# A change to a kernel

A Trainium2 kernel in raw Bass for eight cores. Each change is traced through the code before it is run; then its result is given, and at the end why.

## The inputs

From the reference program:

~~~python
kernel_name = 'mk_seq_preln_d1_jaxref_r8_e5c564'
~~~

The reference program's inputs, by name, type and shape, before any split over the cores:

~~~text
L0_attn_hidden_states: float32 [4, 512, 512]
L0_attn_up_w: float32 [128, 512]
L0_attn_gate_w: float32 [128, 512]
L0_attn_local_point: float32 [128]
L0_attn_local_approx_output: float32 [512, 128]
L0_attn_fuse_weight: float32 [512, 128, 6]
L0_attn_discount_factor: float32 [6]
L0_attn_ffn_gate_w: float32 [1248, 512]
L0_attn_ffn_up_w: float32 [1248, 512]
L0_attn_ffn_down_w: float32 [512, 1248]
L0_ffn_qweight: int32 [512, 512]
L0_ffn_scales: float32 [8192, 1]
L0_ffn_zeros: float32 [8192, 1]
L0_ffn_bias: float32 [512]
~~~

## The kernel

This version passes the check below.

~~~python
import math
from contextlib import ExitStack
import concourse.bass as bass
from concourse import mybir
P = 128
ALU = mybir.AluOpType
ACT = mybir.ActivationFunctionType
F32 = mybir.dt.float32
F32R = mybir.dt.float32r
BF16 = mybir.dt.bfloat16
I32 = mybir.dt.int32
CORES = 8
THD = 2.5
GRAD_ORDER_MIN = 4
EPS = 1e-5
QGROUP = 32
GU_RAW_SLOTS = 7
THIRD_RAW_SLOTS = 6
GU_SLOTS = 3
DOWN_SLOTS = 4
H_SLOTS = 3
GU_BANKS = 4
DOWN_LAG = 2
BRANCH_STEP = 2
WARM_COLUMNS = 512
WARM_START, WARM_STATS, WARM_SCALE, WARM_NORM, WARM_TURN = 7, 2, 2, 1, 3
def block_kernel(nc, x, first, pairs, branch, thirds, q_w, q_scales, q_zeros, bias, out):
    T, H = x.shape
    TILES = T // P
    K = H // P
    GUW = 2 * H
    POINT, DISCOUNT = GUW, GUW + 1
    RAW_W = branch.shape[1]
    POWERS = RAW_W - DISCOUNT + 1
    PAIRS = pairs.shape[0] + first.shape[0] // 2 + 1
    STEPS = thirds.shape[0]
    FFN_CHUNKS = STEPS - 1
    LAST_CHUNK = FFN_CHUNKS - 1
    assert H == 512 and TILES == 2 and POWERS == 1 + 2 * (PAIRS - STEPS)
    def chunk_of(s):
        return None if s == BRANCH_STEP else s - (s > BRANCH_STEP)
    def step_of(f):
        return f + (f >= BRANCH_STEP)
    with ExitStack() as ctx:
        def sb(name, shape, dt):
            return ctx.enter_context(nc.sbuf_tensor(name, shape, dt))
        def bank(name):
            return ctx.enter_context(nc.psum_tensor(name, [P, 512], F32))
        def sem(name):
            return ctx.enter_context(nc.semaphore(name))
        X = sb("X", [P, TILES, H], F32)
        x_bias = sb("x_bias", [P, TILES, H], F32)
        xhat = sb("xhat", [P, TILES, H], F32)
        xT_hi = sb("xT_hi", [P, K, T], F32R)
        xT_lo = sb("xT_lo", [P, K, T], F32R)
        gu_raw = sb("gu_raw", [P, GU_RAW_SLOTS, RAW_W], F32)
        third_raw = sb("third_raw", [P, THIRD_RAW_SLOTS, H], F32)
        gu_w = sb("gu_w", [P, GU_SLOTS, 2, GUW], F32R)
        down_w = sb("down_w", [P, DOWN_SLOTS, 2, H], F32R)
        fuse_w = sb("fuse_w", [P, 2, POWERS, H], F32R)
        q_val = sb("q_val", [P, K, H], F32)
        q_zero = sb("q_zero", [P, H], F32)
        q_scale = sb("q_scale", [P, H], F32)
        q_split = sb("q_split", [P, 2, K, H], F32R)
        silu_gate = sb("silu_gate", [P, 2, T], F32)
        h = sb("h", [P, 2, T], F32)
        hT = sb("hT", [P, H_SLOTS, 2, T], F32R)
        power = sb("power", [P, POWERS, T], F32)
        kept = sb("kept", [P, T], F32)
        delta = sb("delta", [P, T], F32)
        abs_delta = sb("abs_delta", [P, T], F32)
        rT = sb("rT", [P, POWERS, 2, T], F32R)
        out_sb = sb("out_sb", [P, TILES, H], F32)
        bias_sb = sb("bias_sb", [P, H], F32)
        ident = sb("ident", [P, P], F32)
        warm = sb("warm", [P, P], BF16)
        x1_sum = sb("x1_sum", [P, TILES], F32)
        x1_mean = sb("x1_mean", [P, TILES], F32)
        bn = sb("bn", [P, 2 * TILES, 6], F32)
        mean_var = sb("mean_var", [P, 2 * TILES, 2], F32)
        var_eps = sb("var_eps", [P, 2 * TILES], F32)
        rstd = sb("rstd", [P, 2 * TILES], F32)
        minus_half = sb("minus_half", [P, 1], F32)
        lp = sb("lp", [P, 1], F32)
        minus_disc = sb("minus_disc", [P, POWERS - 1], F32)
        e_base = sb("e_base", [P, POWERS - 1], F32)
        coef = sb("coef", [P, POWERS - 1], F32)
        sum_bank = [bank(f"sum_bank{i}") for i in range(TILES)]
        turn_bank = [bank(f"turn_bank{i}") for i in range(TILES)]
        gu_bank = [bank(f"gu_bank{i}") for i in range(GU_BANKS)]
        FIRST = [(0, 0, K // 2, turn_bank[0]), (0, K // 2, K // 2, gu_bank[2]), (1, 0, K, turn_bank[1])]
        SECOND = [(0, 0, K, turn_bank[0]), (1, 0, K // 2, turn_bank[1]), (1, K // 2, K // 2, gu_bank[-1])]
        x_loaded = [sem(f"x_loaded{i}") for i in range(TILES)]
        point_copied = sem("point_copied")
        silu_set = sem("silu_set")
        bias_loaded = sem("bias_loaded")
        half_loaded = [sem(f"half_loaded{i}") for i in range(2)]
        gu_loaded = [sem(f"gu_loaded{i}") for i in range(GU_RAW_SLOTS)]
        third_loaded = [sem(f"third_loaded{i}") for i in range(THIRD_RAW_SLOTS)]
        q_loaded = sem("q_loaded")
        const_set = sem("const_set")
        warm_set = sem("warm_set")
        ident_ready = sem("ident_ready")
        bn_ready = sem("bn_ready")
        mean_ready = sem("mean_ready")
        var_eps_ready = sem("var_eps_ready")
        rstd_ready = sem("rstd_ready")
        xhat_ready = [sem(f"xhat_ready{n}") for n in range(2)]
        turned = [sem(f"turned{n}") for n in range(2)]
        xT_hi_ready = [[sem(f"xT_hi_ready{n}{p}") for p in range(len(turns))]
                       for n, turns in enumerate((FIRST, SECOND))]
        xT_lo_ready = [sem(f"xT_lo_ready{n}") for n in range(2)]
        minus_disc_ready = sem("minus_disc_ready")
        coef_ready = sem("coef_ready")
        gu_hi = sem("gu_hi")
        first_gu_lo = sem("first_gu_lo")
        gu_lo = sem("gu_lo")
        third_hi = sem("third_hi")
        third_lo = sem("third_lo")
        gu_done = sem("gu_done")
        silu_done = sem("silu_done")
        first_tile_done = sem("first_tile_done")
        first_silu_done = sem("first_silu_done")
        first_h_ready = sem("first_h_ready")
        first_h_turned = sem("first_h_turned")
        h_ready = sem("h_ready")
        h_hi = sem("h_hi")
        h_lo = sem("h_lo")
        down_done = sem("down_done")
        delta_ready = sem("delta_ready")
        abs_ready = sem("abs_ready")
        up_copied = sem("up_copied")
        power_ready = sem("power_ready")
        r_hi = sem("r_hi")
        r_lo = sem("r_lo")
        q_sub = sem("q_sub")
        q_mul = sem("q_mul")
        q_hi = sem("q_hi")
        q_lo = sem("q_lo")
        sum_done = sem("sum_done")
        x1_ready = sem("x1_ready")
        x1_mean_ready = sem("x1_mean_ready")
        bias_added = sem("bias_added")
        linear_done = sem("linear_done")
        out_ready = sem("out_ready")
        stored = sem("stored")
        def gu_hi_count(s, half=1):
            return 2 * s + half + 1 if s < 2 else s + 3
        def gu_lo_count(s, half=1):
            return half + 1 if s < 2 else s + 1
        first_bank = [gu_bank[0], sum_bank[1]]
        def power_count(m):
            return m if m <= GRAD_ORDER_MIN else m + 1
        def parts_with(i, k):
            return [p for p, (tile, k0, ks, _) in enumerate(SECOND) if tile == i and k0 <= k < k0 + ks]
        def token_tile(i):
            return slice(i * P, (i + 1) * P)
        Q_STEP = 10
        Q_HALF = K // 2
        POWERS_AT = {BRANCH_STEP + m: [m] for m in range(1, POWERS)}
        SPLITS_AT = {BRANCH_STEP + m + 2: [m] for m in range(POWERS)}
        HALF = H // 2
        OUT_PARTS = [(0, 0, H), (1, 0, HALF), (1, HALF, HALF)]
        block = ctx.enter_context(nc.Block())
        @block.sync
        def _(sp):
            def load_gu(i):
                slot = i % GU_RAW_SLOTS
                if i >= GU_RAW_SLOTS:
                    if i == GU_RAW_SLOTS:
                        sp.wait_ge(first_gu_lo, 2)
                    else:
                        sp.wait_ge(gu_lo, gu_lo_count(i - GU_RAW_SLOTS))
                    if i - GU_RAW_SLOTS == BRANCH_STEP:
                        sp.wait_ge(point_copied, 1)
                        sp.wait_ge(minus_disc_ready, 1)
                if i == BRANCH_STEP:
                    sp.dma_start(gu_raw[:, slot, :], branch[:, :]).then_inc(gu_loaded[slot], 16)
                else:
                    sp.dma_start(gu_raw[:, slot, 0:GUW], pairs[i - 2 - (i > BRANCH_STEP), :, :]) \
                        .then_inc(gu_loaded[slot], 16)
            def load_third(i):
                slot = i % THIRD_RAW_SLOTS
                if i >= THIRD_RAW_SLOTS:
                    sp.wait_ge(third_lo, i - THIRD_RAW_SLOTS + 1)
                sp.dma_start(third_raw[:, slot, :], thirds[i, :, :]).then_inc(third_loaded[slot], 16)
            def load_q():
                sp.dma_start(q_val[:, :, :].rearrange("p k n -> p (k n)").bitcast(I32), q_w[:, :]) \
                    .then_inc(q_loaded, 16)
                for dst, src in ((q_zero, q_zeros), (q_scale, q_scales)):
                    groups = src.shape[0]
                    sp.dma_start(dst[:, :], src.unsqueeze(1).to_broadcast([groups, P // groups, H])) \
                        .then_inc(q_loaded, 16)
            for i in range(TILES):
                sp.dma_start(X[:, i, :], x[i * P:(i + 1) * P, :]).then_inc(x_loaded[i], 16)
            for i in range(2):
                sp.dma_start(gu_raw[:, i, 0:H], first[2 * i, :, :]).then_inc(half_loaded[i], 16)
                sp.dma_start(gu_raw[:, i, H:GUW], first[2 * i + 1, :, :]).then_inc(gu_loaded[i], 16)
            for i in range(2, PAIRS):
                load_gu(i)
                if 0 <= i - 2 < STEPS:
                    load_third(i - 2)
            load_q()
            sp.dma_start(bias_sb[:, :], bias.unsqueeze(0).to_broadcast([P, H])).then_inc(bias_loaded, 16)
            for n, (i, c, w) in enumerate(OUT_PARTS):
                sp.wait_ge(out_ready, n + 1)
                sp.dma_start(out[i * P:(i + 1) * P, c:c + w], out_sb[:, i, c:c + w]).then_inc(stored, 16)
            sp.wait_ge(stored, 16 * len(OUT_PARTS))
        @block.gpsimd
        def _(pool):
            pool.memset(ident[:, :], 0.0).then_inc(const_set, 1)
            pool.memset(minus_half[:, :], -0.5).then_inc(const_set, 1)
            pool.memset(e_base[:, :], math.e).then_inc(const_set, 1)
            pool.wait_ge(const_set, 3)
            pool.affine_select(out=ident[:, :], in_=ident[:, :], compare_op=ALU.not_equal, fill=1.0,
                               base=0, pattern=[[-1, P]], channel_multiplier=1).then_inc(ident_ready, 1)
            def inv_std(n):
                pool.wait_ge(var_eps_ready, n + 1)
                pool.tensor_tensor(rstd[:, n:n + 1], var_eps[:, n:n + 1], minus_half[:, :], ALU.pow) \
                    .then_inc(rstd_ready, 1)
            for i in range(TILES):
                inv_std(i)
            pool.wait_ge(gu_loaded[BRANCH_STEP], 16)
            pool.tensor_copy(lp[:, :], gu_raw[:, BRANCH_STEP, POINT:DISCOUNT]).then_inc(point_copied, 1)
            pool.tensor_scalar(minus_disc[:, :], gu_raw[:, BRANCH_STEP, DISCOUNT:RAW_W], -1.0, None, ALU.mult) \
                .then_inc(minus_disc_ready, 1)
            pool.wait_ge(minus_disc_ready, 1)
            pool.tensor_tensor(coef[:, :], e_base[:, :], minus_disc[:, :], ALU.pow).then_inc(coef_ready, 1)
            pool.wait_ge(bias_loaded, 16)
            for i in range(TILES):
                inv_std(TILES + i)
                pool.wait_ge(x1_ready, i + 1)
                pool.tensor_tensor(x_bias[:, i, :], X[:, i, :], bias_sb[:, :], ALU.add) \
                    .then_inc(bias_added, 1)
        @block.scalar
        def _(act):
            def split_turned(n, p):
                i, k, ks, bank = (FIRST, SECOND)[n][p]
                act.wait_ge(turned[n], p + 1)
                act.activation(xT_hi[:, k:k + ks, token_tile(i)],
                               bank[:, 0:ks * P].rearrange("p (k n) -> p k n", k=ks), ACT.Copy) \
                    .then_inc(xT_hi_ready[n][p], 1)
            def half_gu_hi(i, half):
                act.wait_ge((half_loaded, gu_loaded)[half][i], 16)
                cols = slice(half * H, (half + 1) * H)
                act.activation(gu_w[:, i, 0, cols], gu_raw[:, i, cols], ACT.Copy).then_inc(gu_hi, 1)
            def split_gu(i):
                act.wait_ge(gu_loaded[i % GU_RAW_SLOTS], 16 * (i // GU_RAW_SLOTS + 1))
                if i < STEPS:
                    if i >= GU_SLOTS:
                        act.wait_ge(gu_done, i - GU_SLOTS + 1)
                    dst = gu_w[:, i % GU_SLOTS, 0, :]
                else:
                    m = 1 + 2 * (i - STEPS)
                    dst = fuse_w[:, 0, m:m + 2, :].rearrange("p m n -> p (m n)")
                act.activation(dst, gu_raw[:, i % GU_RAW_SLOTS, 0:GUW], ACT.Copy).then_inc(gu_hi, 1)
            def split_third(s):
                act.wait_ge(third_loaded[s % THIRD_RAW_SLOTS], 16 * (s // THIRD_RAW_SLOTS + 1))
                if s == BRANCH_STEP:
                    dst = fuse_w[:, 0, 0, :]
                else:
                    f = chunk_of(s)
                    dst = down_w[:, f % DOWN_SLOTS, 0, :]
                    if f >= DOWN_SLOTS:
                        act.wait_ge(down_done, f - DOWN_SLOTS + 1)
                act.activation(dst, third_raw[:, s % THIRD_RAW_SLOTS, :], ACT.Copy).then_inc(third_hi, 1)
            def first_silu():
                act.wait_ge(first_tile_done, 1)
                act.activation(silu_gate[:, 0, token_tile(0)], first_bank[0][:, 0:P], ACT.Silu) \
                    .then_inc(first_silu_done, 1)
                act.wait_ge(gu_done, 1)
                act.activation(silu_gate[:, 0, token_tile(1)], first_bank[1][:, 0:P], ACT.Silu) \
                    .then_inc(silu_done, 1)
            def silu(s):
                f = chunk_of(s)
                act.wait_ge(gu_done, s + 1)
                if f >= 2:
                    act.wait_ge(h_ready, f - 1)
                act.activation(silu_gate[:, f % 2, :], gu_bank[s % GU_BANKS][:, 0:T], ACT.Silu) \
                    .then_inc(silu_done, 1)
            def split_h(f):
                if f == 0:
                    act.wait_ge(first_h_turned, 1)
                    src = turn_bank[0][:, 0:T]
                else:
                    act.wait_ge(h_ready, f + 1)
                    src = h[:, f % 2, :]
                if f >= H_SLOTS:
                    act.wait_ge(down_done, f - H_SLOTS + 1)
                act.activation(hT[:, f % H_SLOTS, 0, :], src, ACT.Copy).then_inc(h_hi, 1)
            def split_power(m):
                if m == 0:
                    act.wait_ge(up_copied, 1)
                    act.activation(rT[:, 0, 0, :], power[:, 0, :], ACT.Copy).then_inc(r_hi, 1)
                else:
                    act.wait_ge(power_ready, power_count(m))
                    if m == 1:
                        act.wait_ge(coef_ready, 1)
                    act.activation(rT[:, m, 0, :], power[:, m, :], ACT.Copy, scale=coef[:, m - 1:m]) \
                        .then_inc(r_hi, 1)
            def split_q(half):
                act.wait_ge(q_mul, half + 1)
                ks = slice(half * Q_HALF, (half + 1) * Q_HALF)
                act.activation(q_split[:, 0, ks, :], q_val[:, ks, :], ACT.Copy).then_inc(q_hi, 1)
            act.wait_ge(warm_set, 1)
            act.activation(silu_gate[:, 0, 0:1], warm[:, 0:1], ACT.Silu).then_inc(silu_set, 1)
            split_turned(0, 0)
            half_gu_hi(0, 0)
            split_turned(0, 1)
            split_turned(0, 2)
            half_gu_hi(0, 1)
            for half in range(2):
                half_gu_hi(1, half)
            first_silu()
            for s in range(STEPS + 1):
                before = s - 1
                for m in SPLITS_AT.get(s, []):
                    split_power(m)
                if before == BRANCH_STEP:
                    act.wait_ge(delta_ready, 1)
                    act.activation(power[:, 0, :], gu_bank[BRANCH_STEP % GU_BANKS][:, 0:T], ACT.Copy) \
                        .then_inc(up_copied, 1)
                    act.activation(abs_delta[:, :], delta[:, :], ACT.Abs).then_inc(abs_ready, 1)
                elif before > 0:
                    silu(before)
                if before >= 0:
                    split_third(before)
                if before >= 0 and before != BRANCH_STEP:
                    split_h(chunk_of(before))
                if s + 2 < PAIRS:
                    split_gu(s + 2)
            for half in range(2):
                split_q(half)
            for p in range(len(SECOND)):
                split_turned(1, p)
        @block.tensor
        def _(pe):
            def product(ps, pairs, first, last):
                for j, (a, b) in enumerate(pairs):
                    mm = pe.matmul(ps, a, b, start=(first and j == 0), stop=(last and j == len(pairs) - 1))
                return mm
            def turn(n, p):
                i, k0, ks, bank = (FIRST, SECOND)[n][p]
                pe.wait_ge(xhat_ready[n], p + 1)
                for k in range(ks):
                    mm = pe.transpose(bank[:, k * P:(k + 1) * P], xhat[:, i, (k0 + k) * P:(k0 + k + 1) * P],
                                      ident[:, :])
                mm.then_inc(turned[n], 1)
            def warm_up(n, columns=WARM_COLUMNS):
                times = columns // P
                for _ in range(n):
                    pe.matmul(gu_bank[1][:, 0:columns].rearrange("p (j n) -> p j n", j=times), warm[:, :],
                              warm[:, :].unsqueeze(1).to_broadcast([P, times, P]), start=True, stop=True)
            def half_term(s, half, part, xT, first, last):
                for k in range(K):
                    col = half * H + k * P
                    mm = pe.matmul(gu_bank[s % GU_BANKS][:, half * T:(half + 1) * T], gu_w[:, s % GU_SLOTS, part, col:col + P], xT[:, k, :],
                                   start=(first and k == 0), stop=(last and k == K - 1))
                return mm
            def first_turns():
                pe.wait_ge(x_loaded[0], 16)
                warm_up(WARM_STATS)
                pe.wait_ge(mean_ready, 1)
                warm_up(WARM_SCALE)
                pe.wait_ge(rstd_ready, 1)
                warm_up(WARM_NORM)
                turn(0, 0)
                turn(0, 1)
                warm_up(WARM_TURN, WARM_COLUMNS // 2)
                turn(0, 2)
            def first_term(i, ks, part, xT, first=False, last=False):
                for k in ks:
                    mm = pe.matmul(first_bank[i][:, 0:2 * P], xT[:, k, token_tile(i)],
                                   gu_w[:, 0, part, 2 * k * P:2 * (k + 1) * P],
                                   start=(first and k == ks[0]), stop=(last and k == ks[-1]))
                return mm
            def first_gate_up():
                near, far = range(K // 2), range(K // 2, K)
                pe.wait_ge(xT_hi_ready[0][0], 1)
                pe.wait_ge(gu_hi, 1)
                first_term(0, near, 0, xT_hi, first=True)
                pe.wait_ge(xT_lo_ready[0], 1)
                first_term(0, near, 0, xT_lo)
                pe.wait_ge(first_gu_lo, 1)
                first_term(0, near, 1, xT_hi)
                pe.wait_ge(xT_hi_ready[0][2], 1)
                first_term(1, near, 0, xT_hi, first=True)
                first_term(1, near, 1, xT_hi)
                pe.wait_ge(xT_hi_ready[0][1], 1)
                pe.wait_ge(gu_hi, 2)
                first_term(0, far, 0, xT_hi)
                first_term(1, far, 0, xT_hi)
                pe.wait_ge(xT_lo_ready[0], 3)
                first_term(0, far, 0, xT_lo)
                first_term(1, near, 0, xT_lo)
                pe.wait_ge(first_gu_lo, 2)
                first_term(0, far, 1, xT_hi, last=True).then_inc(first_tile_done, 1)
                first_term(1, far, 0, xT_lo)
                first_term(1, far, 1, xT_hi, last=True).then_inc(gu_done, 1)
            def turn_first_h():
                pe.wait_ge(first_h_ready, 1)
                pe.wait_ge(h_ready, 1)
                for i in range(TILES):
                    mm = pe.transpose(turn_bank[0][:, token_tile(i)], h[:, 0, token_tile(i)], ident[:, :])
                mm.then_inc(first_h_turned, 1)
            def gate_up(s):
                if s >= GU_BANKS:
                    last_use = s - GU_BANKS
                    if last_use == BRANCH_STEP:
                        pe.wait_ge(up_copied, 1)
                        pe.wait_ge(delta_ready, 1)
                    else:
                        pe.wait_ge(h_ready, chunk_of(last_use) + 1)
                for half in range(2):
                    if half == 0 or s == 1:
                        pe.wait_ge(gu_hi, gu_hi_count(s, half))
                    half_term(s, half, 0, xT_hi, True, False)
                    half_term(s, half, 0, xT_lo, False, False)
                    if half == 0 or s == 1:
                        pe.wait_ge(gu_lo, gu_lo_count(s, half))
                    mm = half_term(s, half, 1, xT_hi, False, True)
                mm.then_inc(gu_done, 1)
            def into_sum(i, a_hi, a_lo, w_hi, w_lo, first, last):
                return product(sum_bank[i][:, :], [(a_hi, w_hi), (a_hi, w_lo), (a_lo, w_hi)], first, last)
            def down(f, i, last):
                if i == 0:
                    pe.wait_ge(h_lo, f + 1)
                    pe.wait_ge(third_lo, step_of(f) + 1)
                return into_sum(i, hT[:, f % H_SLOTS, 0, token_tile(i)], hT[:, f % H_SLOTS, 1, token_tile(i)],
                                down_w[:, f % DOWN_SLOTS, 0, :], down_w[:, f % DOWN_SLOTS, 1, :],
                                f == 0, last)
            def fuse(m, i):
                if i == 0:
                    pe.wait_ge(r_lo, m + 1)
                    if m == 0:
                        pe.wait_ge(third_lo, BRANCH_STEP + 1)
                    else:
                        pe.wait_ge(gu_lo, gu_lo_count(STEPS + (m - 1) // 2))
                into_sum(i, rT[:, m, 0, token_tile(i)], rT[:, m, 1, token_tile(i)],
                         fuse_w[:, 0, m, :], fuse_w[:, 1, m, :], False, False)
            def linear(n, hook=None):
                i, c, w = OUT_PARTS[n]
                for t, (xT, part) in enumerate([(xT_hi, 0), (xT_hi, 1), (xT_lo, 0)]):
                    if t == 0 and n == 0:
                        pe.wait_ge(q_hi, 2)
                    if t == 1 and n == 0:
                        pe.wait_ge(q_lo, 2)
                    for k in range(K):
                        for p in parts_with(i, k):
                            if t == 0:
                                pe.wait_ge(xT_hi_ready[1][p], 1)
                            if t == 2:
                                pe.wait_ge(xT_lo_ready[1], p + 1)
                        mm = pe.matmul(gu_bank[n][:, 0:w], xT[:, k, token_tile(i)], q_split[:, part, k, c:c + w],
                                       start=(t == 0 and k == 0), stop=(t == 2 and k == K - 1))
                        if hook is not None:
                            hook(t * K + k)
                mm.then_inc(linear_done, 1)
            pe.wait_ge(warm_set, 1)
            warm_up(WARM_START)
            pe.wait_ge(ident_ready, 1)
            first_turns()
            first_gate_up()
            gate_up(1)
            turn_first_h()
            for s in range(2, STEPS + DOWN_LAG):
                if s < STEPS:
                    gate_up(s)
                f = chunk_of(s - DOWN_LAG)
                if f is not None and f != LAST_CHUNK:
                    for i in range(TILES):
                        mm = down(f, i, False)
                    mm.then_inc(down_done, 1)
            for i in range(TILES):
                for m in range(POWERS):
                    fuse(m, i)
                    if i == 1 and m == 4:
                        turn(1, 0)
                down(LAST_CHUNK, i, True).then_inc(sum_done, 1)
            def turn_last(j):
                if j in (8, 9):
                    turn(1, 1 + j - 8)
            pe.wait_ge(h_ready, FFN_CHUNKS)
            linear(0, turn_last)
            linear(1)
            linear(2)
        @block.vector
        def _(dve):
            def stats(n, i):
                dve.bn_stats(bn[:, n, :], X[:, i, :]).then_inc(bn_ready, 1)
                dve.wait_ge(bn_ready, n + 1)
                dve.bn_aggr(mean_var[:, n, :], bn[:, n, :]).then_inc(mean_ready, 1)
                dve.wait_ge(mean_ready, n + 1)
                dve.tensor_scalar(var_eps[:, n:n + 1], mean_var[:, n, 1:2], EPS, None, ALU.add) \
                    .then_inc(var_eps_ready, 1)
            def split_turned(n, p):
                i, k, ks, bank = (FIRST, SECOND)[n][p]
                dve.wait_ge(xT_hi_ready[n][p], 1)
                dve.tensor_tensor(xT_lo[:, k:k + ks, token_tile(i)],
                                  bank[:, 0:ks * P].rearrange("p (k n) -> p k n", k=ks),
                                  xT_hi[:, k:k + ks, token_tile(i)].bitcast(F32), ALU.subtract) \
                    .then_inc(xT_lo_ready[n], 1)
            def half_gu_split(i, half):
                dve.wait_ge(gu_hi, gu_hi_count(i, half))
                cols = slice(half * H, (half + 1) * H)
                dve.tensor_tensor(gu_w[:, i, 1, cols], gu_raw[:, i, cols], gu_w[:, i, 0, cols].bitcast(F32),
                                  ALU.subtract).then_inc(gu_lo if i else first_gu_lo, 1)
            def split_gu(i):
                dve.wait_ge(gu_hi, gu_hi_count(i))
                if i < STEPS:
                    hi, lo = gu_w[:, i % GU_SLOTS, 0, :], gu_w[:, i % GU_SLOTS, 1, :]
                else:
                    m = 1 + 2 * (i - STEPS)
                    hi, lo = (fuse_w[:, part, m:m + 2, :].rearrange("p m n -> p (m n)") for part in range(2))
                dve.tensor_tensor(lo, gu_raw[:, i % GU_RAW_SLOTS, 0:GUW], hi.bitcast(F32), ALU.subtract) \
                    .then_inc(gu_lo, 1)
            def split_third(s):
                dve.wait_ge(third_hi, s + 1)
                if s == BRANCH_STEP:
                    hi, lo = fuse_w[:, 0, 0, :], fuse_w[:, 1, 0, :]
                else:
                    slot = chunk_of(s) % DOWN_SLOTS
                    hi, lo = down_w[:, slot, 0, :], down_w[:, slot, 1, :]
                dve.tensor_tensor(lo, third_raw[:, s % THIRD_RAW_SLOTS, :], hi.bitcast(F32), ALU.subtract) \
                    .then_inc(third_lo, 1)
            def first_gated():
                for i, silus, ready in ((0, first_silu_done, first_h_ready), (1, silu_done, h_ready)):
                    dve.wait_ge(silus, 1)
                    dve.tensor_tensor(h[:, 0, token_tile(i)], first_bank[i][:, P:2 * P],
                                      silu_gate[:, 0, token_tile(i)], ALU.mult).then_inc(ready, 1)
            def gated(s):
                f = chunk_of(s)
                dve.wait_ge(silu_done, f + 1)
                if f >= 2:
                    dve.wait_ge(h_hi, f - 1)
                    dve.wait_ge(h_lo, f - 1)
                dve.tensor_tensor(h[:, f % 2, :], gu_bank[s % GU_BANKS][:, T:2 * T], silu_gate[:, f % 2, :],
                                  ALU.mult).then_inc(h_ready, 1)
            def split_h(f):
                dve.wait_ge(h_hi, f + 1)
                src = turn_bank[0][:, 0:T] if f == 0 else h[:, f % 2, :]
                dve.tensor_tensor(hT[:, f % H_SLOTS, 1, :], src,
                                  hT[:, f % H_SLOTS, 0, :].bitcast(F32), ALU.subtract).then_inc(h_lo, 1)
            def branch_delta():
                dve.wait_ge(gu_done, BRANCH_STEP + 1)
                dve.wait_ge(point_copied, 1)
                dve.tensor_scalar(delta[:, :], gu_bank[BRANCH_STEP % GU_BANKS][:, T:2 * T], lp[:, 0:1], None,
                                  ALU.subtract).then_inc(delta_ready, 1)
                dve.wait_ge(delta_ready, 1)
            def next_power(m):
                if m == 1:
                    dve.wait_ge(up_copied, 1)
                else:
                    dve.wait_ge(power_ready, power_count(m) - 1)
                src = kept[:, :] if m == GRAD_ORDER_MIN + 1 else power[:, m - 1, :]
                dve.tensor_tensor(power[:, m, :], src, delta[:, :], ALU.mult).then_inc(power_ready, 1)
                if m == GRAD_ORDER_MIN:
                    dve.wait_ge(abs_ready, 1)
                    dve.wait_ge(power_ready, m)
                    dve.scalar_tensor_tensor(out=kept[:, :], in0=abs_delta[:, :], scalar=THD,
                                             in1=power[:, m, :], op0=ALU.is_le, op1=ALU.mult) \
                        .then_inc(power_ready, 1)
            def split_power(m):
                dve.wait_ge(r_hi, m + 1)
                hi = rT[:, m, 0, :].bitcast(F32)
                if m == 0:
                    dve.tensor_tensor(rT[:, 0, 1, :], power[:, 0, :], hi, ALU.subtract).then_inc(r_lo, 1)
                else:
                    dve.scalar_tensor_tensor(out=rT[:, m, 1, :], in0=power[:, m, :], scalar=coef[:, m - 1:m],
                                             in1=hi, op0=ALU.mult, op1=ALU.subtract).then_inc(r_lo, 1)
            def over_half(tile):
                return tile[:, :].unsqueeze(1).to_broadcast([P, Q_HALF, H])
            def centre_q(half):
                dve.wait_ge(q_loaded, 48)
                ks = slice(half * Q_HALF, (half + 1) * Q_HALF)
                dve.tensor_tensor(q_val[:, ks, :], q_val[:, ks, :].bitcast(I32), over_half(q_zero), ALU.subtract) \
                    .then_inc(q_sub, 1)
            def scale_q(half):
                dve.wait_ge(q_sub, half + 1)
                ks = slice(half * Q_HALF, (half + 1) * Q_HALF)
                dve.tensor_tensor(q_val[:, ks, :], q_val[:, ks, :], over_half(q_scale), ALU.mult) \
                    .then_inc(q_mul, 1)
            def split_q(half):
                dve.wait_ge(q_hi, half + 1)
                ks = slice(half * Q_HALF, (half + 1) * Q_HALF)
                dve.tensor_tensor(q_split[:, 1, ks, :], q_val[:, ks, :], q_split[:, 0, ks, :].bitcast(F32),
                                  ALU.subtract).then_inc(q_lo, 1)
            def first_norm(p):
                i, k, ks, _ = FIRST[p]
                dve.wait_ge(rstd_ready, i + 1)
                cols = slice(k * P, (k + ks) * P)
                dve.tensor_scalar(xhat[:, i, cols], X[:, i, cols], mean_var[:, i, 0:1], rstd[:, i:i + 1],
                                  ALU.subtract, ALU.mult).then_inc(xhat_ready[0], 1)
            dve.memset(warm[:, :], 1.0).then_inc(warm_set, 1)
            for i in range(TILES):
                dve.wait_ge(x_loaded[i], 16)
                stats(i, i)
            for p in range(len(FIRST)):
                first_norm(p)
            split_turned(0, 0)
            half_gu_split(0, 0)
            split_turned(0, 1)
            split_turned(0, 2)
            half_gu_split(0, 1)
            for half in range(2):
                half_gu_split(1, half)
            first_gated()
            for s in range(STEPS + 1):
                before = s - 1
                if before == BRANCH_STEP:
                    branch_delta()
                elif before > 0:
                    gated(before)
                for m in POWERS_AT.get(s, []):
                    next_power(m)
                for m in SPLITS_AT.get(s, []):
                    split_power(m)
                if before >= 0:
                    split_third(before)
                if before >= 0 and before != BRANCH_STEP:
                    split_h(chunk_of(before))
                if s + 2 < PAIRS:
                    split_gu(s + 2)
                if Q_STEP <= s < Q_STEP + 2:
                    centre_q(s - Q_STEP)
            for half in range(2):
                scale_q(half)
            for half in range(2):
                split_q(half)
            def finish(n):
                i, c, w = OUT_PARTS[n]
                dve.wait_ge(linear_done, n + 1)
                dve.wait_ge(bias_added, i + 1)
                dve.scalar_tensor_tensor(out=out_sb[:, i, c:c + w], in0=gu_bank[n][:, 0:w],
                                         scalar=rstd[:, TILES + i:TILES + i + 1],
                                         in1=x_bias[:, i, c:c + w], op0=ALU.mult, op1=ALU.add) \
                    .then_inc(out_ready, 1)
            for i in range(TILES):
                dve.wait_ge(sum_done, i + 1)
                dve.scalar_tensor_tensor(out=X[:, i, :], in0=sum_bank[i][:, :], scalar=1.0, in1=X[:, i, :],
                                         op0=ALU.mult, op1=ALU.add, accum_out=x1_sum[:, i:i + 1]) \
                    .then_inc(x1_ready, 1)
                dve.wait_ge(x1_ready, i + 1)
                dve.tensor_scalar(x1_mean[:, i:i + 1], x1_sum[:, i:i + 1], 1.0 / H, None, ALU.mult) \
                    .then_inc(x1_mean_ready, 1)
                dve.wait_ge(x1_mean_ready, i + 1)
                parts = [p for p in range(len(SECOND)) if SECOND[p][0] == i]
                for p in parts:
                    cols = slice(SECOND[p][1] * P, (SECOND[p][1] + SECOND[p][2]) * P)
                    dve.tensor_scalar(xhat[:, i, cols], X[:, i, cols], x1_mean[:, i:i + 1], None,
                                      ALU.subtract).then_inc(xhat_ready[1], 1)
                stats(TILES + i, i)
                for p in parts:
                    split_turned(1, p)
            for n in range(len(OUT_PARTS)):
                finish(n)
def kernel(**inputs):
    import numpy as np
    import concourse.bacc as bacc
    from concourse.bass_utils import run_bass_kernel_spmd
    given = {k.replace("L0_", ""): np.asarray(v) for k, v in inputs.items()}
    shape = given["attn_hidden_states"].shape
    H = shape[-1]
    x = given["attn_hidden_states"].reshape(CORES, -1, H)
    F = given["attn_ffn_gate_w"].shape[0]
    padded = -(-F // P) * P
    K = H // P
    order = np.arange(H).reshape(P, K).T.reshape(-1)
    def pad(w):
        return np.concatenate([w, np.zeros((padded - F, H), w.dtype)])
    def by_chunk(w):
        return w[:, order].reshape(-1, P, K, P).transpose(0, 3, 2, 1).reshape(-1, P, H)
    def steps(ffn, branch):
        return np.concatenate([ffn[:BRANCH_STEP], branch, ffn[BRANCH_STEP:]])
    gate_up = steps(np.concatenate([by_chunk(pad(given["attn_ffn_gate_w"])),
                                    by_chunk(pad(given["attn_ffn_up_w"]))], axis=2),
                    np.concatenate([by_chunk(given["attn_up_w"]), by_chunk(given["attn_gate_w"])], axis=2))
    fuse = given["attn_fuse_weight"][order].transpose(2, 1, 0)
    fuse_count = fuse.shape[0]
    fuse = fuse.reshape(-1, 2, P, H).transpose(0, 2, 1, 3).reshape(-1, P, 2 * H)
    x = x[:, :, order]
    arrays = {
        "x": x[0],
        "first": np.concatenate([gate_up[0].reshape(P, 2, 2, K // 2, P).transpose(2, 0, 3, 1, 4).reshape(2, P, H),
                                 gate_up[1].reshape(P, 2, H).transpose(1, 0, 2)]),
        "pairs": np.concatenate([gate_up[2:BRANCH_STEP], gate_up[BRANCH_STEP + 1:], fuse]),
        "branch": np.concatenate([gate_up[BRANCH_STEP], given["attn_local_point"][:, None],
                                  np.broadcast_to(given["attn_discount_factor"], (P, fuse_count))], axis=1),
        "thirds": steps(pad(given["attn_ffn_down_w"][order].T).reshape(-1, P, H),
                        given["attn_local_approx_output"][order].T[None]),
        "q_w": given["ffn_qweight"][order].T.reshape(P, K * H),
        "q_scales": given["ffn_scales"].reshape(H, -1)[order].T,
        "q_zeros": given["ffn_zeros"].reshape(H, -1)[order].T,
        "bias": given["ffn_bias"][order],
    }
    arrays = {k: np.ascontiguousarray(v) for k, v in arrays.items()}
    nc = bacc.Bacc("TRN2", target_bir_lowering=False, num_devices=CORES)
    args = [nc.dram_tensor(k, v.shape, mybir.dt.from_np(v.dtype), kind="ExternalInput").ap()
            for k, v in arrays.items()]
    args.append(nc.dram_tensor("out", x[0].shape, mybir.dt.float32, kind="ExternalOutput").ap())
    block_kernel(nc, *args)
    r = run_bass_kernel_spmd(nc, [dict(arrays, x=np.ascontiguousarray(x[c])) for c in range(CORES)],
                             core_ids=list(range(CORES)))
    out = np.concatenate([r.results[c]["out"] for c in range(CORES)])
    return out[:, np.argsort(order)].reshape(shape)
~~~

## The check

Each version is built for the chip and then run in the instruction-level simulator with its race detector on. The run must end, and the outputs must be finite and agree with the reference within bounds. A version can fail by a data race, a semaphore race, a deadlock, NaN or inf, wrong values, a read of memory that it has not written, or a refusal by the build. The simulator fills memory that was never written with NaN and refuses most reads of bytes that still belong to an earlier tile.

## Change 1, to the kernel above

~~~diff
--- before.py
+++ after.py
@@ -23,7 +23,7 @@
 DOWN_LAG = 2
 BRANCH_STEP = 2
 WARM_COLUMNS = 512
-WARM_START, WARM_STATS, WARM_SCALE, WARM_NORM, WARM_TURN = 7, 2, 2, 1, 3
+WARM_START, WARM_STATS, WARM_NORM, WARM_TURN = 7, 2, 1, 4
 def block_kernel(nc, x, first, pairs, branch, thirds, q_w, q_scales, q_zeros, bias, out):
     T, H = x.shape
     TILES = T // P
@@ -62,6 +62,9 @@
         q_zero = sb("q_zero", [P, H], F32)
         q_scale = sb("q_scale", [P, H], F32)
         q_split = sb("q_split", [P, 2, K, H], F32R)
+        scale_rows = sb("scale_rows", [P, T], F32)
+        scale_cols = sb("scale_cols", [P, T], F32)
+        gate = sb("gate", [P, 2, T], F32)
         silu_gate = sb("silu_gate", [P, 2, T], F32)
         h = sb("h", [P, 2, T], F32)
         hT = sb("hT", [P, H_SLOTS, 2, T], F32R)
@@ -117,6 +120,11 @@
         gu_lo = sem("gu_lo")
         third_hi = sem("third_hi")
         third_lo = sem("third_lo")
+        scale_spread = sem("scale_spread")
+        scale_turned = sem("scale_turned")
+        scale_ready = sem("scale_ready")
+        gate_scaled = sem("gate_scaled")
+        branch_scaled = sem("branch_scaled")
         gu_done = sem("gu_done")
         silu_done = sem("silu_done")
         first_tile_done = sem("first_tile_done")
@@ -220,6 +228,9 @@
                     .then_inc(rstd_ready, 1)
             for i in range(TILES):
                 inv_std(i)
+            pool.wait_ge(rstd_ready, TILES)
+            pool.tensor_copy(scale_rows[:, :].rearrange("p (i n) -> p i n", i=TILES),
+                             rstd[:, 0:TILES].unsqueeze(2).to_broadcast([P, TILES, P])).then_inc(scale_spread, 1)
             pool.wait_ge(gu_loaded[BRANCH_STEP], 16)
             pool.tensor_copy(lp[:, :], gu_raw[:, BRANCH_STEP, POINT:DISCOUNT]).then_inc(point_copied, 1)
             pool.tensor_scalar(minus_disc[:, :], gu_raw[:, BRANCH_STEP, DISCOUNT:RAW_W], -1.0, None, ALU.mult) \
@@ -266,18 +277,21 @@
                 act.activation(dst, third_raw[:, s % THIRD_RAW_SLOTS, :], ACT.Copy).then_inc(third_hi, 1)
             def first_silu():
                 act.wait_ge(first_tile_done, 1)
-                act.activation(silu_gate[:, 0, token_tile(0)], first_bank[0][:, 0:P], ACT.Silu) \
+                act.wait_ge(rstd_ready, TILES)
+                act.activation(silu_gate[:, 0, token_tile(0)], first_bank[0][:, 0:P], ACT.Silu, scale=rstd[:, 0:1]) \
                     .then_inc(first_silu_done, 1)
                 act.wait_ge(gu_done, 1)
-                act.activation(silu_gate[:, 0, token_tile(1)], first_bank[1][:, 0:P], ACT.Silu) \
+                act.activation(silu_gate[:, 0, token_tile(1)], first_bank[1][:, 0:P], ACT.Silu, scale=rstd[:, 1:2]) \
                     .then_inc(silu_done, 1)
+            def copy_scale():
+                act.wait_ge(scale_turned, 1)
+                act.activation(scale_cols[:, :], turn_bank[0][:, T:2 * T], ACT.Copy).then_inc(scale_ready, 1)
             def silu(s):
                 f = chunk_of(s)
-                act.wait_ge(gu_done, s + 1)
+                act.wait_ge(gate_scaled, f)
                 if f >= 2:
                     act.wait_ge(h_ready, f - 1)
-                act.activation(silu_gate[:, f % 2, :], gu_bank[s % GU_BANKS][:, 0:T], ACT.Silu) \
-                    .then_inc(silu_done, 1)
+                act.activation(silu_gate[:, f % 2, :], gate[:, f % 2, :], ACT.Silu).then_inc(silu_done, 1)
             def split_h(f):
                 if f == 0:
                     act.wait_ge(first_h_turned, 1)
@@ -311,6 +325,7 @@
             half_gu_hi(0, 1)
             for half in range(2):
                 half_gu_hi(1, half)
+            copy_scale()
             first_silu()
             for s in range(STEPS + 1):
                 before = s - 1
@@ -321,10 +336,10 @@
                     act.activation(power[:, 0, :], gu_bank[BRANCH_STEP % GU_BANKS][:, 0:T], ACT.Copy) \
                         .then_inc(up_copied, 1)
                     act.activation(abs_delta[:, :], delta[:, :], ACT.Abs).then_inc(abs_ready, 1)
-                elif before > 0:
-                    silu(before)
                 if before >= 0:
                     split_third(before)
+                if before > 0 and before != BRANCH_STEP:
+                    silu(before)
                 if before >= 0 and before != BRANCH_STEP:
                     split_h(chunk_of(before))
                 if s + 2 < PAIRS:
@@ -361,13 +376,16 @@
                 pe.wait_ge(x_loaded[0], 16)
                 warm_up(WARM_STATS)
                 pe.wait_ge(mean_ready, 1)
-                warm_up(WARM_SCALE)
-                pe.wait_ge(rstd_ready, 1)
                 warm_up(WARM_NORM)
                 turn(0, 0)
                 turn(0, 1)
                 warm_up(WARM_TURN, WARM_COLUMNS // 2)
                 turn(0, 2)
+            def turn_scales():
+                pe.wait_ge(scale_spread, 1)
+                for i in range(TILES):
+                    mm = pe.transpose(turn_bank[0][:, T + i * P:T + (i + 1) * P], scale_rows[:, token_tile(i)], ident[:, :])
+                mm.then_inc(scale_turned, 1)
             def first_term(i, ks, part, xT, first=False, last=False):
                 for k in ks:
                     mm = pe.matmul(first_bank[i][:, 0:2 * P], xT[:, k, token_tile(i)],
@@ -381,6 +399,7 @@
                 first_term(0, near, 0, xT_hi, first=True)
                 pe.wait_ge(xT_lo_ready[0], 1)
                 first_term(0, near, 0, xT_lo)
+                turn_scales()
                 pe.wait_ge(first_gu_lo, 1)
                 first_term(0, near, 1, xT_hi)
                 pe.wait_ge(xT_hi_ready[0][2], 1)
@@ -400,6 +419,7 @@
             def turn_first_h():
                 pe.wait_ge(first_h_ready, 1)
                 pe.wait_ge(h_ready, 1)
+                pe.wait_ge(scale_ready, 1)
                 for i in range(TILES):
                     mm = pe.transpose(turn_bank[0][:, token_tile(i)], h[:, 0, token_tile(i)], ident[:, :])
                 mm.then_inc(first_h_turned, 1)
@@ -491,6 +511,7 @@
                 dve.wait_ge(bn_ready, n + 1)
                 dve.bn_aggr(mean_var[:, n, :], bn[:, n, :]).then_inc(mean_ready, 1)
                 dve.wait_ge(mean_ready, n + 1)
+            def add_eps(n):
                 dve.tensor_scalar(var_eps[:, n:n + 1], mean_var[:, n, 1:2], EPS, None, ALU.add) \
                     .then_inc(var_eps_ready, 1)
             def split_turned(n, p):
@@ -544,8 +565,10 @@
             def branch_delta():
                 dve.wait_ge(gu_done, BRANCH_STEP + 1)
                 dve.wait_ge(point_copied, 1)
-                dve.tensor_scalar(delta[:, :], gu_bank[BRANCH_STEP % GU_BANKS][:, T:2 * T], lp[:, 0:1], None,
-                                  ALU.subtract).then_inc(delta_ready, 1)
+                dve.tensor_tensor(delta[:, :], gu_bank[BRANCH_STEP % GU_BANKS][:, T:2 * T], scale_cols[:, :],
+                                  ALU.mult).then_inc(branch_scaled, 1)
+                dve.wait_ge(branch_scaled, 1)
+                dve.tensor_scalar(delta[:, :], delta[:, :], lp[:, 0:1], None, ALU.subtract).then_inc(delta_ready, 1)
                 dve.wait_ge(delta_ready, 1)
             def next_power(m):
                 if m == 1:
@@ -585,18 +608,29 @@
                 ks = slice(half * Q_HALF, (half + 1) * Q_HALF)
                 dve.tensor_tensor(q_split[:, 1, ks, :], q_val[:, ks, :], q_split[:, 0, ks, :].bitcast(F32),
                                   ALU.subtract).then_inc(q_lo, 1)
-            def first_norm(p):
+            def centre(p):
                 i, k, ks, _ = FIRST[p]
-                dve.wait_ge(rstd_ready, i + 1)
                 cols = slice(k * P, (k + ks) * P)
-                dve.tensor_scalar(xhat[:, i, cols], X[:, i, cols], mean_var[:, i, 0:1], rstd[:, i:i + 1],
-                                  ALU.subtract, ALU.mult).then_inc(xhat_ready[0], 1)
+                dve.tensor_scalar(xhat[:, i, cols], X[:, i, cols], mean_var[:, i, 0:1], None,
+                                  ALU.subtract).then_inc(xhat_ready[0], 1)
+            def scale_gate(s):
+                f = chunk_of(s)
+                dve.wait_ge(gu_done, s + 1)
+                if f == 1:
+                    dve.wait_ge(scale_ready, 1)
+                if f >= 2:
+                    dve.wait_ge(silu_done, f - 1)
+                dve.tensor_tensor(gate[:, f % 2, :], gu_bank[s % GU_BANKS][:, 0:T], scale_cols[:, :], ALU.mult) \
+                    .then_inc(gate_scaled, 1)
             dve.memset(warm[:, :], 1.0).then_inc(warm_set, 1)
             for i in range(TILES):
                 dve.wait_ge(x_loaded[i], 16)
                 stats(i, i)
-            for p in range(len(FIRST)):
-                first_norm(p)
+                for p in range(len(FIRST)):
+                    if FIRST[p][0] == i:
+                        centre(p)
+            for i in range(TILES):
+                add_eps(i)
             split_turned(0, 0)
             half_gu_split(0, 0)
             split_turned(0, 1)
@@ -610,13 +644,15 @@
                 if before == BRANCH_STEP:
                     branch_delta()
                 elif before > 0:
-                    gated(before)
+                    scale_gate(before)
                 for m in POWERS_AT.get(s, []):
                     next_power(m)
                 for m in SPLITS_AT.get(s, []):
                     split_power(m)
                 if before >= 0:
                     split_third(before)
+                if before > 0 and before != BRANCH_STEP:
+                    gated(before)
                 if before >= 0 and before != BRANCH_STEP:
                     split_h(chunk_of(before))
                 if s + 2 < PAIRS:
@@ -637,7 +673,7 @@
                     .then_inc(out_ready, 1)
             for i in range(TILES):
                 dve.wait_ge(sum_done, i + 1)
-                dve.scalar_tensor_tensor(out=X[:, i, :], in0=sum_bank[i][:, :], scalar=1.0, in1=X[:, i, :],
+                dve.scalar_tensor_tensor(out=X[:, i, :], in0=sum_bank[i][:, :], scalar=rstd[:, i:i + 1], in1=X[:, i, :],
                                          op0=ALU.mult, op1=ALU.add, accum_out=x1_sum[:, i:i + 1]) \
                     .then_inc(x1_ready, 1)
                 dve.wait_ge(x1_ready, i + 1)
@@ -650,6 +686,7 @@
                     dve.tensor_scalar(xhat[:, i, cols], X[:, i, cols], x1_mean[:, i:i + 1], None,
                                       ALU.subtract).then_inc(xhat_ready[1], 1)
                 stats(TILES + i, i)
+                add_eps(TILES + i)
                 for p in parts:
                     split_turned(1, p)
             for n in range(len(OUT_PARTS)):
~~~

### Trace

1. The hunks, in order:
   - Constants: `WARM_SCALE` is gone, `WARM_TURN` is 4.
   - SBUF: `scale_rows`, `scale_cols`, `gate` are added.
   - Semaphores: `scale_spread`, `scale_turned`, `scale_ready`, `gate_scaled`, `branch_scaled`.
   - Pool: a copy of `rstd[:, 0:2]` broadcast into `scale_rows`.
   - ACT: `first_silu` scales by `rstd`; `copy_scale` reads `turn_bank[0][:, T:2*T]`; `silu` reads `gate`; `split_third` moves ahead of `silu`.
   - PE: one `rstd_ready` wait dropped; `turn_scales` added; a `scale_ready` wait before `turn_first_h`.
   - DVE: `add_eps` split from `stats`; `branch_delta` in two ops; `first_norm` becomes `centre`; `scale_gate` added; `gated` moves after `split_third`; the residual op scales by `rstd[:, i:i+1]`.

2. Names and space. `WARM_SCALE` was used only in `first_turns`, where its call is deleted. New SBUF per partition is 1024 + 1024 + 2048 = 4096 bytes. `POWERS` is odd, and each power costs 4096 + 1024 + 2048 + 28 = 7196 bytes. With 7 powers:
   - `X`, `x_bias`, `xhat`, two `xT`: 20480.
   - `gu_raw` 7*1031*4 = 28868; `third_raw` 12288; `gu_w` 24576; `down_w` 16384; `fuse_w` 28672: running 131268.
   - the q tensors 28672: 159940. `silu_gate`, `h`, `hT`: 170180. `power`, `kept`, `delta`, `abs_delta`: 180420. `rT`: 194756.
   - `out_sb`, `bias_sb`, `ident`, `warm`: 201668, plus about 300 of small tiles.

   The new total is near 206060. The Trainium skill's SBUF page gives about 208 KiB usable, 212992 bytes. Nine powers would have put the old kernel near 216300, which its pass excludes. It fits by nearly 7 KB. PSUM stays at eight banks.

3. Mathematics. Is anything left unscaled? `xhat` is now x - mean, so gate and up are raw products lacking rstd per token. In step 0 tokens lie on output partitions (`xT[:, k, token_tile(i)]` is stationary), so `scale=rstd[:, 0:1]` and `rstd[:, 1:2]` scale the right rows. For later chunks the output is [feature, token], and `scale_gate` multiplies by `scale_cols`. Up stays raw everywhere: `h` = silu(scaled gate) * raw up. In the branch, `power[0]` is raw up and `delta` is scaled gate minus `lp`; every `power`, `kept` and `rT` is linear in raw up. So `sum_bank` lacks exactly one rstd per token, and `scalar=rstd[:, i:i+1]` restores it, tokens being on partitions. X is added unscaled. The values agree up to rounding.

4. `scale_cols` layout. `scale_rows[p, i*128+n]` = rstd[p, i]; the transpose gives [n, p] = rstd[p, i] at columns 256 + i*128 + p. `copy_scale` takes 256:512 into columns 0:256, matching the T order of `gu_bank`.

5. Does `turn_scales` collide in `turn_bank[0]`? It writes columns 256:512 while columns 0:256 hold part 0 of `FIRST`. Before it PE has passed `xT_hi_ready[0][0]` ≥ 1 and `xT_lo_ready[0]` ≥ 1, so the ACT and DVE reads of part 0 are over. The next reader is `copy_scale`, after `scale_turned`. The next writer, `turn_first_h`, waits `scale_ready` ≥ 1. The open accumulation groups are in `gu_bank[0]` and `sum_bank[1]`; the PSUM page limits bit clearing to the written bank, so they are untouched.

6. Start-up cycle? DVE runs stats(0), centre parts 0 and 1, stats(1), centre part 2, then both `add_eps`. `xhat_ready[0]` counts 1, 2, 3 in part order, as `turn` expects. Pool waits `var_eps_ready` 1 and 2, then its own `rstd_ready` ≥ 2, then spreads; nothing there needs PE or ACT. PE reaches `turn_scales` after all first turns, so ACT's earlier `split_turned` and `half_gu_hi` calls finish without it. `copy_scale` then `first_silu` follow. No cycle.

7. Removed waits. `first_norm` carried DVE's only wait on `rstd_ready`. Is the late read of `rstd[:, i]` ordered? DVE waits `scale_ready` ≥ 1 in `scale_gate(1)`; that follows `scale_turned`, then `scale_spread`, issued by Pool after `rstd_ready` ≥ 2. The chain covers both columns. Pool's later writes go to columns 2 and 3, disjoint bytes. PE's dropped `rstd_ready` wait guarded nothing it now reads. `add_eps(n)` follows the `mean_ready` n+1 wait in `stats`.

8. `gate` slots. `scale_gate` at s=1: f=1, slot 1, `gate_scaled` = 1; ACT `silu(1)` waits ≥ 1. s=3: f=2, slot 0, waits `silu_done` ≥ 1. s=4: f=3, slot 1, waits `silu_done` ≥ 2, meaning chunks 0 and 1 are finished, so the old slot has been read. The last chunk follows the same f-1 count. `silu_gate` keeps its `h_ready` ≥ f-1 guard.

9. Bank reuse. The gate half was read by ACT, now by DVE. `gate_up(s)` for s ≥ 4 waits `h_ready` of chunk s-4, and that `gated` waited on a silu that waited on `gate_scaled`; both reads precede the PE write. For the branch, `gate_up(6)` waits `up_copied` and `delta_ready`; the ACT copy of bank 2 waits `delta_ready`, which comes after the PSUM read, closed by `branch_scaled`. No DVE/ACT overlap in that bank. The in-place `delta` rewrite is fenced by `branch_scaled` ≥ 1.

10. Loop deadlock by reordering? Per step ACT runs split_power, branch copies, split_third, silu, split_h, split_gu; DVE runs scale_gate or branch_delta, powers, split_power, split_third, gated, split_h, split_gu, and in two steps centre_q. DVE `split_third` needs ACT `split_third`, which needs only its load and older `down_done`. ACT `silu` needs DVE `scale_gate`, earlier in that DVE step. DVE `gated` needs that silu. At s=3 DVE `next_power(1)` needs `up_copied`, which needs `delta_ready`, already issued. For f=4 `down_done` ≥ 1 comes from PE step 2, behind earlier splits. All edges point backward.

11. Operands. `scale_gate` and the first `branch_delta` op take one PSUM and one SBUF input; Pool touches only SBUF; all start at partition 0. Each new semaphore has one producing engine.

12. Weighing: no fault is found. The riskiest new access is the write of `turn_bank[0][:, T:2*T]`, closed before by `pe.wait_ge(xT_lo_ready[0], 1)` and after by `pe.wait_ge(scale_ready, 1)`. The forecast is a pass.

Verdict before the run: it passes the check (chance of passing: 93 in 100).

### Result

The version passed the check. It also gave the right result on a Trainium2 chip.

## Why change 1 passed

A near version failed with a data race:

~~~text
PsumBankConflict: PSUM bank conflict (core 0): DVE READ(gu_bank3) and the earlier PE WRITE(gu_bank3) both use PSUM bank 7, partitions 0-31, and nothing orders them: the earlier instruction is PE instruction #128 and engine DVE is only synchronized with PE instructions through #116.
Prior Instruction I-459 :  PE Matmult out=[dt.float32@gu_bank3_set+256:[[512, 128], [1, 256]]] in=[dt.float32r@xT_hi_set+768:[[1024, 128], [1, 256]], dt.float32r@gu_w_set+1920:[[6144, 128], [1, 128]]] start_tensor_calc=False stop_tensor_calc=True tile_size=(128, 128) tile_position=(0, 0)  update:S[gu_done]++1
[cut]
~~~

From that version to this one (the hunks that bear on the fault; 4 others are left out):

~~~diff
--- before.py
+++ after.py
@@ -124,5 +124,4 @@
         scale_turned = sem("scale_turned")
         scale_ready = sem("scale_ready")
-        gate_done = sem("gate_done")
         gate_scaled = sem("gate_scaled")
         branch_scaled = sem("branch_scaled")
@@ -440,6 +440,4 @@
                         pe.wait_ge(gu_lo, gu_lo_count(s, half))
                     mm = half_term(s, half, 1, xT_hi, False, True)
-                    if half == 0 and s != BRANCH_STEP:
-                        mm.then_inc(gate_done, 1)
                 mm.then_inc(gu_done, 1)
             def into_sum(i, a_hi, a_lo, w_hi, w_lo, first, last):
@@ -618,5 +616,5 @@
             def scale_gate(s):
                 f = chunk_of(s)
-                dve.wait_ge(gate_done, f)
+                dve.wait_ge(gu_done, s + 1)
                 if f == 1:
                     dve.wait_ge(scale_ready, 1)
~~~

The easiest place to break is the new Vector-engine read in `scale_gate`. It takes only the gate half, `gu_bank[s % GU_BANKS][:, 0:T]`, but `gate_up(s)` then writes the up half into columns T to 2T of the same bank. The line that keeps it right is `dve.wait_ge(gu_done, s + 1)`: in `gate_up`, `gu_done` rises only on the last matmul of the second half.

The near version raised `gate_done` after the first half (`if half == 0 and s != BRANCH_STEP`), and `scale_gate` waited for that. Its message fits. PE #128 writes `gu_bank3_set+256`, the up half, and updates `gu_done`, while DVE is synchronized only through #116. The gap is 12 matmuls, three terms of K = 4, exactly the up half. The reader is likely `scale_gate(3)`; the message does not print the DVE instruction.

The deciding rule is the Trainium skill's PSUM page, and the message applies it: guard by bank and quadrant, not by address, since disjoint columns of one bank still collide. The page measured the matmul-write against Vector-read pair as an error on trn2. The near version on a chip is not run.

The trace in hindsight. The forecast was right. No step tests the deciding risk, reading the gate half while the up half is written: step 8 counts `gate` slots without the `gu_done` wait, and step 9 covers bank reuse, the DVE and ACT reads of the branch's bank and the rewrite of `delta`.

Step 5, "open accumulation groups are in `gu_bank[0]` and `sum_bank[1]`", is false: at `turn_scales` only `gu_bank[0]` is open, and `sum_bank[1]` starts after `xT_hi_ready[0][2]`.

Step 9, "waits `h_ready` of chunk s-4", is false: at s = 7 the bank's last user is step 3, chunk 2. Its "silu that waited on `gate_scaled`" fails at s = 4, where `first_silu` read that bank, `gu_bank[0]`, itself after `first_tile_done`.

The space sum in step 2 infers 7 powers; the pass settles that it fits.

To carry over. When a change lets an engine read part of a PSUM bank, check that each TensorE write anywhere in that bank and quadrant, not just the write of the columns it reads, is either covered by its wait or itself waits for the read.
